# A change to a kernel

A Trainium2 kernel in raw Bass. Each change is traced through the code before it is run; then its result is given, and at the end why.

## The inputs

From the reference program:

~~~python
kernel_name = 'mk_seq_preln_d2_jaxref_r8_997d31'
~~~

The reference program's inputs, by name, type and shape:

~~~text
L0_attn_x: float32 [1, 2048, 256]
L0_attn_Wq: float32 [16, 256, 16]
L0_attn_bq: float32 [16, 16]
L0_attn_Wk: float32 [16, 256, 16]
L0_attn_bk: float32 [16, 16]
L0_attn_Wv: float32 [16, 256, 16]
L0_attn_bv: float32 [16, 16]
L0_attn_Wo: float32 [256, 256]
L0_attn_bo: float32 [256]
L0_ffn_gate_weight: float32 [32, 256]
L0_ffn_gate_up_proj: float32 [32, 192, 256]
L0_ffn_down_proj: float32 [32, 256, 96]
L0_ffn_merge_groups: int32 [32]
L0_ffn_dominant_experts: int32 [8]
L1_attn_Wq: float32 [256, 256]
L1_attn_bq: float32 [256]
L1_attn_Wk: float32 [256, 256]
L1_attn_bk: float32 [256]
L1_attn_Wv: float32 [256, 256]
L1_attn_bv: float32 [256]
L1_attn_Wo: float32 [256, 256]
L1_attn_bo: float32 [256]
L1_ffn_gate_w: float32 [256, 8]
L1_ffn_w1: float32 [8, 256, 128]
L1_ffn_b1: float32 [8, 128]
L1_ffn_w2: float32 [8, 128, 256]
L1_ffn_b2: float32 [8, 256]
L1_ffn_shared_w1: float32 [256, 256]
L1_ffn_shared_b1: float32 [256]
L1_ffn_shared_w2: float32 [256, 256]
L1_ffn_shared_b2: float32 [256]
~~~

## The kernel

This version passes the check below. Parts that the changes do not touch are left out, as marked.

~~~python
from contextlib import ExitStack
import concourse.bass as bass
from concourse import mybir
F32 = mybir.dt.float32
BF16 = mybir.dt.bfloat16
I32 = mybir.dt.int32
U32 = mybir.dt.uint32
ALU = mybir.AluOpType
ACT = mybir.ActivationFunctionType
AX = mybir.AxisListType
P = 128
T = 2048
D = 256
KD = D // P
NT = T // P
TB = 512
NB = T // TB
TPB = TB // P
H = 16
HD = D // H
G = 4
NG = H // G
EPS = 1e-5
NEG = -3.0e38
ONES_PAIR = 1.0019378662109375
R_SLOPE = 0
R_POS = 6
R_QK = 12
R_MAX = R_QK + 6 * HD
KA = R_MAX
KB = R_MAX + 3
Q_PARTS = (0, 0, 0, 1, 1, 2)
K_PARTS = (0, 1, 2, 0, 1, 0)
# ... lines 34 to 40 left out
MMAX = max(M0, M1)
ACC_BANKS = (5, 6)
TR_BANK = 7
SIDE_BANK = 0
HID_BANKS = (1, 2, 3, 4)
O_BANK = 4
A_BANKS = (5, 6, 7)
def pass_a_items():
    blocks = []
    for b in range(NB):
        items = []
        for i in range(TPB * b, TPB * b + TPB):
            keys = (i + 1) * P
            for c in range(keys // TB):
                items += [(i, h, 1, c * TB, TB) for h in range(G)]
            w = keys % TB
            if w:
                n = min(G, TB // w)
                items += [(i, h, n, keys - w, w) for h in range(0, G, n)]
        blocks.append(items)
    return blocks
def pass_b_units():
    return [(b, j, TB - max(0, j - TPB * b) * P) for b in range(NB) for j in range(TPB * (b + 1))]
STACK_DMAS = 18
UNITS = pass_b_units()
NU = len(UNITS)
A_BLOCKS = pass_a_items()
A_STEPS = [s for b in range(NB) for s in [("max", it) for it in A_BLOCKS[b]] + [("row", b)]]
NA = len(A_STEPS)
assert NA % len(A_BANKS) == 0 and NU % 2 == 0
NSTEP = NG * NA
NBLK = NG * NB
ROWS_NS = 6500
OUT_NS = 2000
def schedule():
    order, step_end, exp_end, pv_end, rows_at = [], [], {}, [], []
    pe = dve = act = out_free = 0.0
    def step_ready(n):
        grp, kind = n // NA, A_STEPS[n % NA][0]
        if grp >= 2 and len(pv_end) < (grp - 1) * NU:
            return None
        if kind == "row":
            return step_end[n - 1] + 400
        return step_end[n - 3] + 100 if n >= 3 else 0.0
# ... lines 85 to 88 left out
    for seg in segments:
# ... lines 90 to 92 left out
        while True:
            if seg[0] == "scores":
                ready = exp_end[k - 1, seg[2]] if k else 0.0
                if j == 0:
                    ready = max(ready, rows_at[blk]) if len(rows_at) > blk else None
            else:
                ready = max(exp_end[k, 1], out_free if j == 0 else 0.0)
            n = len(step_end)
            a = step_ready(n) if n < NSTEP else None
            if a is not None and (a <= pe or ready is None or a < ready):
                kind, what = A_STEPS[n % NA]
                cols = what[2] * what[4] if kind == "max" else P
                pe = max(pe, a) + cols * 0.44
                dve = max(dve, pe + 150) + cols * 1.05 + (55 if kind == "max" else 300)
                step_end.append(dve)
                if kind == "row":
                    rows_at.append(dve + ROWS_NS)
                order.append(("step", n))
                continue
            break
# ... lines 113 to 123 left out
        order.append(seg)
    assert len(step_end) == NSTEP
    return order, pe
SCHEDULE, _ = schedule()
def side_order():
    order, waiting = [], None
    for event in SCHEDULE:
        if event[0] == "values":
            if waiting is not None:
                order.append(waiting)
# ... lines 134 to 145 left out
SIDE_ORDER = side_order()
ACC_ORDER = [("out", p) for p in range(NT // 2)] + [("down", p) for p in range(NT // 2)]
EARLY_OUTS = NT // 2 - 2
TAIL_UNIT = NG * NU - TPB * NB + 2
assert all(e[0] != "step" for e in SCHEDULE[SCHEDULE.index(("values", TAIL_UNIT)):])
TR_AFTER = (0, 2)
LN_ORDER = [(0, b) for b in range(NB)] + [(1, 0), (1, 1), (1, 2), (2, 0), (1, 3), (2, 1), (2, 2), (2, 3)] + [(3, b) for b in range(NB)]
def xn_buffer(n, b):
    def buffer(m, c):
        at = LN_ORDER.index((m, c)) - NB * (1 if m else 0)
        return c % 2 if m == 0 else (2, 0, 1)[(at if m < 3 else c) % 3]
    mine = buffer(n, b)
    before = [x for x in LN_ORDER[:LN_ORDER.index((n, b))] if buffer(*x) == mine]
    return mine, before[-1] if before else None
def two_layers(nc, x, wq0, bq0, wk0, bk0, wv0, bv0, wo0, bo0, router0, gate_up0, down0, merge0, dominant0,
               wq1, bq1, wk1, bk1, wv1, bv1, wo1, bo1, router1, w1, b1, w2, b2, sw1, sb1, sw2, sb2,
               slope_parts, expert_of_row, out):
    with ExitStack() as ctx:
        def sb(name, shape, dt=F32):
            return ctx.enter_context(nc.sbuf_tensor(name, shape, dt))
        def sem(name):
            return ctx.enter_context(nc.semaphore(name))
        def sems(name, n):
            return [sem(f"{name}{i}") for i in range(n)]
        psum = ctx.enter_context(nc.psum_tensor("psum", [P, 8, TB], F32))
# ... lines 171 to 173 left out
        q_stack = sb("q_stack", [P, 2, NB, G, TB], BF16)
        k_stack = sb("k_stack", [P, 2, G, T], BF16)
# ... lines 176 to 237 left out
        iota_e = work[0:3 * E1, 1024:1024 + E1 * H1].rearrange("p (e c) -> p e c", e=E1)
        slope_q = k_stack[0:3 * H, 0, 0, :]
        slope_k = k_stack[0:3 * H, 0, 1, :]
        zero_rows = k_stack[0:3 * H, 0, 2, :]
        pos_hi = k_stack[0:1, 1, 0, :]
        pos_lo = k_stack[0:1, 1, 1, :]
        q_parts = nc.dram_tensor("q_parts", [3, NG, NB, G, HD, TB], BF16, kind="Internal").ap()
        k_parts = nc.dram_tensor("k_parts", [3, D, T], BF16, kind="Internal").ap()
        slopes_q = nc.dram_tensor("slopes_q", [2, 3, H, TB], BF16, kind="Internal").ap()
        slopes_k = nc.dram_tensor("slopes_k", [2, 3, H, T], BF16, kind="Internal").ap()
        positions = nc.dram_tensor("positions", [2, T], BF16, kind="Internal").ap()
# ... lines 249 to 252 left out
        dom_in = sem("dom_in")
        const_pool = sem("const_pool")
        const_dve = sem("const_dve")
        table_out = sem("table_out")
        fixed_in = sem("fixed_in")
        ln_stat = sems("ln_stat", 4)
        ln_var = sems("ln_var", 4)
# ... lines 260 to 262 left out
        ln_xT = sems("ln_xT", 4)
        pj_mm = sems("pj_mm", 2)
        pj_act = sems("pj_act", 2)
        pj_dve = sems("pj_dve", 2)
        pj_cut = sems("pj_cut", 2)
        pj_parts = sems("pj_parts", 2)
        pj_out = [sems(f"pj_out{l}_", 4) for l in range(2)]
        pj_v = sems("pj_v", 2)
        xb_done = sems("xb_done", 3)
        at_stack = sems("at_stack", 2)
        at_ones = sems("at_ones", 2)
        at_vst = sems("at_vst", 2)
        at_score = sems("at_score", 2)
        at_exp = sems("at_exp", 2)
        at_pv = sems("at_pv", 2)
        at_ofree = sems("at_ofree", 2)
        at_dve = sems("at_dve", 2)
        at_yn = sems("at_yn", 2)
        at_y = [sems(f"at_y{l}_", 2) for l in range(2)]
# ... lines 282 to 295 left out
        hid_mm = sems("hid_mm", 2)
        hid_act = sems("hid_act", 2)
        hid_up = sems("hid_up", 2)
        hid_done = sems("hid_done", 2)
        down_mm = sems("down_mm", 2)
        x_out = sem("x_out")
        SMALL = 19
        MIX_DMAS = 3 * G0 + sum(I0 * g % P + I0 > P for g in range(G0))
        CONST_POOL_1, CONST_POOL = 9, 15
        CONST_DVE_1, CONST_DVE = 3, 7
        A_W = ((wq0, wk0, wv0, wo0), (wq1, wk1, wv1, wo1))
        SIDE = (2 + M0, 3 + E1)
        GATE_ITEMS = (2, 3)
        block = ctx.enter_context(nc.Block())
        @block.sync
        def _(sp):
            xv = x.rearrange("a (i p) c -> p (a i) c", p=P)
            for b in range(NB):
                sp.dma_start(xs[:, b * TPB:(b + 1) * TPB, :], xv[:, b * TPB:(b + 1) * TPB, :]).then_inc(x_in[b], 16)
            def load_attn(l):
                for n, w in enumerate(A_W[l]):
                    sp.dma_start(w_attn[:, n, :, :], w.rearrange("(k p) c -> p k c", p=P)).then_inc(wattn_in[l], 16)
# ... lines 318 to 323 left out
            sp.dma_start(brow[:, 4, :], sb2.rearrange("(a c) -> a c", a=1).broadcast_to([P, D])).then_inc(small_in, 16)
            sp.dma_start(hb[:, 0:E1], b1).then_inc(small_in, 16)
            sp.dma_start(hb[:, E1:M1], sb1).then_inc(small_in, 16)
            sp.dma_start(b2_s[:, :], b2).then_inc(small_in, 16)
# ... lines 328 to 334 left out
            sp.wait_ge(const_dve, CONST_DVE_1)
            sp.wait_ge(const_pool, CONST_POOL_1)
            for l, (tq, tk) in enumerate(((zero_rows, zero_rows), (slope_q, slope_k))):
                sp.dma_start(slopes_q[l].rearrange("r h t -> (r h) t"), tq[:, 0:TB]).then_inc(table_out, 16)
# ... lines 339 to 342 left out
            for r in range(3):
                sp.dma_start(k_stack[R_SLOPE + 2 * r:R_SLOPE + 2 * r + 2, :, :, :].rearrange("a s h t -> a (s h) t"),
                             positions.rearrange("a (b t) -> a b t", b=1).broadcast_to([2, 2 * G, T])).then_inc(fixed_in, 16)
                for par in range(2):
                    for b in range(NB):
                        pos = positions[:, b * TB:(b + 1) * TB].rearrange("a (h t) -> a h t", h=1)
                        sp.dma_start(q_stack[R_POS + 2 * r:R_POS + 2 * r + 2, par, b, :, :], pos.broadcast_to([2, G, TB])).then_inc(fixed_in, 16)
            def load_mix(l):
                if l == 0:
                    sp.wait_ge(dom_in, 16)
                    for g in range(G0):
# ... lines 354 to 358 left out
                        r0 = I0 * g
                        n = min(I0, P - r0 % P)
                        sp.dma_start(down_w[r0 % P:r0 % P + n, r0 // P, :], dn[0:n, :]).then_inc(wmix_in[0], 16)
                        if n < I0:
                            sp.dma_start(down_w[0:I0 - n, r0 // P + 1, :], dn[n:I0, :]).then_inc(wmix_in[0], 16)
                else:
                    for k in range(KD):
                        sp.dma_start(w1_s[:, k, :, :], w1[:, k * P:(k + 1) * P, :].rearrange("e p c -> p e c")).then_inc(wmix_in[1], 16)
                    sp.dma_start(sw1_s, sw1.rearrange("(k p) c -> p k c", p=P)).then_inc(wmix_in[1], 16)
                    sp.dma_start(w2_s[:, 0:E1, :], w2.rearrange("e p c -> p e c")).then_inc(wmix_in[1], 16)
                    sp.dma_start(w2_s[:, E1:M1, :], sw2.rearrange("(k p) c -> p k c", p=P)).then_inc(wmix_in[1], 16)
            def load_stack(l, group):
                hs = slice(group * G, (group + 1) * G)
                par = group % 2
                for r in range(3):
                    sq = slopes_q[l, r, hs, :].rearrange("(a b h) t -> a b (h t)", a=1, b=1).broadcast_to([2, NB, G * TB])
                    sp.dma_start(q_stack[R_SLOPE + 2 * r:R_SLOPE + 2 * r + 2, par, :, :, :].rearrange("a b h t -> a b (h t)"), sq)\
                        .then_inc(at_stack[l], 16)
                    sk = slopes_k[l, r, hs, :].rearrange("(a h) t -> a (h t)", a=1).broadcast_to([2, G * T])
                    sp.dma_start(k_stack[R_POS + 2 * r:R_POS + 2 * r + 2, par, :, :].rearrange("a h t -> a (h t)"), sk)\
                        .then_inc(at_stack[l], 16)
                for n in range(6):
                    rows = slice(R_QK + HD * n, R_QK + HD * n + HD)
                    qv = q_parts[Q_PARTS[n], group:group + 1].rearrange("g b h d t -> d (g b h) t")
                    kv = k_parts[K_PARTS[n]].rearrange("(h d) t -> d h t", d=HD)
                    sp.dma_start(q_stack[rows, par, :, :, :].rearrange("d b h t -> d (b h) t"), qv).then_inc(at_stack[l], 16)
                    sp.dma_start(k_stack[rows, par, :, :], kv[:, hs, :]).then_inc(at_stack[l], 16)
            def store_max(l, blk):
                grp, b = blk // NB, blk % NB
                sp.wait_ge(a_split[l], blk + 1)
                for r in range(3):
                    dst = q_stack[R_MAX + r:R_MAX + r + 1, grp % 2, b, :, :].rearrange("a h c -> a (h c)")
                    sp.dma_start(dst, mrow[:, b % 2, r, :]).then_inc(a_row[l][b % 2], 16)
            def store_y(l, blk):
                grp, b = blk // NB, blk % NB
                r0 = 64 * (grp % 2)
                sp.wait_ge(at_yn[l], blk + 1)
                sp.dma_start(yT[r0:r0 + 64, grp // 2, b * TB:(b + 1) * TB], y_n[0:P:2, b % 2, :]).then_inc(at_y[l][b % 2], 16)
            for l in range(2):
                for n in range(4 * NB):
                    b, which, m = n // 4, n % 4 // 2, n % 2
                    sp.wait_ge(pj_parts[l], n + 1)
                    if which:
                        sp.dma_start(k_parts[:, m * P:(m + 1) * P, b * TB:(b + 1) * TB].rearrange("r p t -> p r t"),
                                     qk_p[:, n % 4, :, :]).then_inc(pj_out[l][n % 4], 16)
                    else:
                        for g in range(2):
                            sp.dma_start(q_parts[:, 2 * m + g, b].rearrange("r h d t -> (h d) r t"),
                                         qk_p[64 * g:64 * g + 64, n % 4, :, :]).then_inc(pj_out[l][n % 4], 16)
                for n in range(4):
                    sp.wait_ge(pj_out[l][n], 16 * (2, 2, 1, 1)[n] * NB)
                if l == 0:
                    sp.wait_ge(const_pool, CONST_POOL)
                load_stack(l, 0)
                for what, n in SIDE_ORDER:
                    if what == "output":
                        store_y(l, n)
                        if n % NB == NB - 1 and n // NB + 2 < NG:
                            load_stack(l, n // NB + 2)
                    elif A_STEPS[n % NA][0] == "row":
                        blk = n // NA * NB + A_STEPS[n % NA][1]
                        store_max(l, blk)
                        if blk == 0:
                            load_stack(l, 1)
                        elif blk == 2:
                            if l == 1:
                                sp.wait_ge(down_mm[0], NT // 2)
# ... lines 426 to 435 left out
        def _(pool):
            pool.memset(ident[:, :], 0.0).then_inc(const_pool, 1)
            pool.memset(tri[:, :], 0.0).then_inc(const_pool, 1)
            pool.memset(zeros[:, :], 0.0).then_inc(const_pool, 1)
            pool.wait_ge(const_pool, 3)
            pool.affine_select(out=ident[:, :], in_=ident[:, :], compare_op=ALU.not_equal, fill=1.0, base=0,
                               pattern=[[-1, P]], channel_multiplier=1).then_inc(const_pool, 1)
            pool.affine_select(out=tri[:, :], in_=tri[:, :], compare_op=ALU.is_ge, fill=NEG, base=0,
                               pattern=[[-1, P]], channel_multiplier=1).then_inc(const_pool, 1)
            pool.iota(pos_hi.rearrange("p (a c) -> p a c", c=8), pattern=[[8, T // 8], [0, 8]], base=0,
                      channel_multiplier=0, allow_small_or_imprecise_dtypes=True).then_inc(const_pool, 1)
            pool.iota(pos_lo.rearrange("p (a c) -> p a c", c=8), pattern=[[0, T // 8], [1, 8]], base=0,
                      channel_multiplier=0, allow_small_or_imprecise_dtypes=True).then_inc(const_pool, 1)
            pool.memset(zero_rows, 0.0).then_inc(const_pool, 1)
            pool.wait_ge(const_pool, 4)
            pool.tensor_copy(ident_bf[:, :], ident[:, :]).then_inc(const_pool, 1)
            def later_constants(b):
                if b == 0:
                    pool.iota(iota8[:, :, :], pattern=[[0, TPB], [1, E1]], base=0, channel_multiplier=0,
                              allow_small_or_imprecise_dtypes=True).then_inc(const_pool, 1)
                    pool.memset(v_stage[:, :, :, :, :, :], 1.0).then_inc(const_pool, 1)
                elif b == 1:
                    pool.memset(k_stack[96:P, :, :, :].rearrange("p s h t -> p (s h t)").bitcast(F32), ONES_PAIR).then_inc(const_pool, 1)
                elif b == 2:
                    pool.iota(iota_g, pattern=[[1, G0], [0, I0]], base=0, channel_multiplier=0,
                              allow_small_or_imprecise_dtypes=True).then_inc(const_pool, 1)
                    pool.wait_ge(const_pool, CONST_POOL_1 + 4)
                    pool.iota(iota_e, pattern=[[1, E1], [0, H1]], base=0, channel_multiplier=0,
                              allow_small_or_imprecise_dtypes=True).then_inc(const_pool, 1)
                else:
                    pool.memset(o_n[:, :], 0.0).then_inc(const_pool, 1)
            def add_row(n, row, b, after, value):
                pool.wait_ge(after, value)
                xv = xs[:, b * TPB:(b + 1) * TPB, :]
                pool.tensor_tensor(xv, xv, brow[:, row:row + 1, :].broadcast_to([P, TPB, D]), ALU.add).then_inc(xb_done[n], 1)
            def stage_v(l, grp):
                pool.tensor_copy(v_stage[:, grp % 2, :, :, :, 0],
                                 v_all[:, :, grp * G * HD:(grp + 1) * G * HD].rearrange("p i (h d) -> p i h d", d=HD)).then_inc(at_vst[l], 1)
            def split_max(l, n):
                b = A_STEPS[n % NA][1]
                blk = n // NA * NB + b
                s = b % 2
                base = 4 * blk
# ... lines 479 to 490 left out
            for l in range(2):
                if l == 0:
                    pool.wait_ge(small_in, 16 * SMALL)
                for b in range(NB):
                    for n in range(4 * b, 4 * b + 4):
                        pool.wait_ge(pj_cut[l], n + 1)
                        pool.tensor_tensor(qk_p[:, n % 4, 2, :], qk_r[:, n % 2, :], qk_p[:, n % 4, 1, :], ALU.subtract).then_inc(pj_parts[l], 1)
                    if l == 0:
                        pool.wait_ge(pj_parts[0], 4 * (b + 1))
                        later_constants(b)
                        pool.wait_ge(const_pool, CONST_POOL_1 + (2, 3, 5, 6)[b])
                pool.wait_ge(pj_v[l], NT)
                stage_v(l, 0)
                stage_v(l, 1)
                for b in range(NB):
                    add_row(l, 2 * l + 1, b, ln_xn[2 * l], TPB * (b + 1))
                for what, n in SIDE_ORDER:
                    if what == "output":
                        grp = n // NB + 2
                        if n % NB == NB - 1 and grp < NG:
                            pool.wait_ge(at_pv[l], (grp - 1) * NU)
                            stage_v(l, grp)
                    elif A_STEPS[n % NA][0] == "row":
                        split_max(l, n)
                if l == 1:
# ... lines 516 to 518 left out
        def _(act):
            def ln_block(n, b):
                act.wait_ge(ln_var[n], b + 1)
                act.activation(lnt[:, 1, :], lnt[:, 0, :], ACT.Sqrt).then_inc(ln_root[n], 1)
            def ln_evac_part(n, b, k):
                act.wait_ge(ln_tr[n], KD * b + k + 1)
                act.activation(xT[:, k, b * TB:(b + 1) * TB], psum[:, TR_BANK, :], ACT.Copy).then_inc(ln_xT[n], 1)
            def ln_evac(n, b):
                for k in range(KD):
                    ln_evac_part(n, b, k)
            def project(l, b):
                for n in range(4):
                    which, m = n // 2, n % 2
                    count = 4 * b + n
                    bank = psum[:, HID_BANKS[n], :]
                    bias = (bcol4 if which == 0 else bcol)[:, l, which, m:m + 1]
                    scale = 0.25 if which == 0 else 1.0
                    act.wait_ge(pj_mm[l], count + 1)
                    if count >= 2:
                        act.wait_ge(pj_dve[l], count - 1)
                    if count >= 4:
                        act.wait_ge(pj_out[l][n], 16 * (2, 2, 1, 1)[n] * b)
                    act.activation(qk_p[:, count % 4, 0, :], bank, ACT.Identity, bias=bias, scale=scale).then_inc(pj_act[l], 1)
                    act.activation(qk_f[:, count % 2, :], bank, ACT.Identity, bias=bias, scale=scale).then_inc(pj_act[l], 1)
            for l in range(2):
# ... lines 544 to 548 left out
                for b in range(NB):
                    if l == 0 and b + 1 < NB:
                        ln_evac(0, b + 1)
                    if l == 0 and b + 2 < NB:
                        ln_block(0, b + 2)
                    if l == 1 and b == 0:
                        ln_block(2, NB - 1)
                    if l == 1 and b == 1:
                        ln_evac(2, NB - 1)
                    project(l, b)
                for k in range(NG * NU):
                    w = UNITS[k % NU][2]
                    for hh in range(2):
                        act.wait_ge(at_score[l], 2 * k + hh + 1)
                        if hh == 0 and k >= 2:
                            act.wait_ge(at_pv[l], k - 1)
                        act.activation(probs[:, (2 * k + hh) % 4, :, 0:w], psum[:, 2 * hh:2 * hh + 2, 0:w], ACT.Exp).then_inc(at_exp[l], 1)
                def hidden_rows(b):
# ... lines 567 to 575 left out
                    else:
                        for m in range(M1):
# ... lines 578 to 585 left out
                            else:
                                act.activation(hidden[:, m, :], bank, ACT.Gelu, bias=hb[:, m:m + 1]).then_inc(hid_act[1], 1)
                            if b + 1 < NB and m - 2 in TR_AFTER:
                                ln_evac_part(3, b + 1, TR_AFTER.index(m - 2))
                def route(b):
                    if l == 0:
                        act.wait_ge(side_free[0], GATE_ITEMS[0] * b + 1)
                        act.activation(rt[:, 1, :, :], rt[:, 0, :, :], ACT.Exp).then_inc(r_exp[l], 1)
                    else:
                        act.wait_ge(r_soft[1], b + 1)
                        act.activation(rsmall[:, 1, :], rsmall[:, 0, :], ACT.Exp).then_inc(r_exp[l], 1)
# ... lines 597 to 599 left out
                for b in range(NB):
# ... lines 601 to 603 left out
                    if b + 1 < NB:
                        route(b + 1)
                    if l == 0 and b:
                        ln_block(2, b - 1)
                        ln_evac(2, b - 1)
        @block.tensor
        def _(pe):
# ... lines 611 to 623 left out
            def transpose_rows(n, b):
                for k in range(KD):
                    transpose_part(n, b, k)
            def project(l, b):
                if b == 0:
                    pe.wait_ge(wattn_in[l], 64)
                pe.wait_ge(ln_xT[2 * l], KD * (b + 1))
                for n in range(4):
                    which, m = n // 2, n % 2
                    if b:
                        pe.wait_ge(pj_act[l], 2 * (4 * (b - 1) + n + 1))
                    for k in range(KD):
                        last = pe.matmul(psum[:, HID_BANKS[n], :], w_attn[:, which, k, m * P:(m + 1) * P], xT[:, k, b * TB:(b + 1) * TB],
                                         start=(k == 0), stop=(k == KD - 1))
                    last.then_inc(pj_mm[l], 1)
            def project_values(l):
                for n in range(NT // 2):
                    if n < 4:
                        pe.wait_ge(pj_act[l], 2 * (4 * (NB - 1) + n + 1))
                    else:
                        pe.wait_ge(pj_v[l], 2 * (n - 4) + 2)
                    for q in range(2):
                        i = 2 * n + q
                        for k in range(KD):
                            last = pe.matmul(psum[:, HID_BANKS[n % 4], q * D:(q + 1) * D], xT[:, k, i * P:(i + 1) * P], w_attn[:, 2, k, :],
                                             start=(k == 0), stop=(k == KD - 1))
                    last.then_inc(pj_mm[l], 1)
            def step_mm(l, n):
                grp, (kind, what) = n // NA, A_STEPS[n % NA]
                slot = psum[:, A_BANKS[n % 3], :]
                par = grp % 2
                if n >= 3:
                    pe.wait_ge(a_max[l], n - 2)
                if kind == "row":
                    pe.wait_ge(a_nm[l], grp * NB + what + 1)
                    last = pe.transpose(slot[0:G * TPB, 0:P], nmax[:, :, :].rearrange("p h i -> p (h i)"), ident[:, :])
                    last.then_inc(a_mm[l], 1)
                    return
                if n % NA == 0:
                    pe.wait_ge(at_stack[l], (grp + 1) * STACK_DMAS * 16)
                i, h0, nh, s0, w = what
                for h in range(nh):
                    diag = s0 + w == (i + 1) * P
                    dst = slot[:, h * w:(h + 1) * w]
                    last = pe.matmul(dst, q_stack[0:KA, par, i // TPB, h0 + h, i % TPB * P:(i % TPB + 1) * P], k_stack[0:KA, par, h0 + h, s0:s0 + w],
                                     start=True, stop=not diag)
                    if diag:
                        last = pe.matmul(dst[:, w - P:w], ident_bf[:, :], tri[:, :], start=False, stop=True)
                last.then_inc(a_mm[l], 1)
            def scores(l, k, hh):
                grp, (b, j, w) = k // NU, UNITS[k % NU]
                if j == 0 and hh == 0:
                    pe.wait_ge(a_row[l][b % 2], 48 * (grp * 2 + b // 2 + 1))
                if k:
                    pe.wait_ge(at_exp[l], 2 * (k - 1) + hh + 1)
                for h in (2 * hh, 2 * hh + 1):
                    diag = j >= TPB * b
                    last = pe.matmul(psum[:, h, 0:w], k_stack[0:KB, grp % 2, h, j * P:(j + 1) * P], q_stack[0:KB, grp % 2, b, h, TB - w:TB],
                                     start=True, stop=not diag)
                    if diag:
                        last = pe.matmul(psum[:, h, 0:P], tri[:, :], ident_bf[:, :], start=False, stop=True)
                last.then_inc(at_score[l], 1)
            def values(l, k):
                grp, (b, j, w) = k // NU, UNITS[k % NU]
                blk = grp * NB + b
                if j == 0:
                    if blk:
                        pe.wait_ge(at_ofree[l], blk)
                    if b == 0:
                        pe.wait_ge(at_vst[l], grp + 1)
                pe.wait_ge(at_exp[l], 2 * k + 2)
                for h in range(G):
                    last = pe.matmul(psum[32 * h:32 * h + 32, O_BANK, TB - w:TB], v_stage[:, grp % 2, j, h, :, :].rearrange("p d a -> p (d a)"),
                                     probs[:, (2 * k + h // 2) % 4, h % 2, 0:w], start=(j == 0), stop=(j == TPB * (b + 1) - 1),
                                     skip_group_check=True)
                last.then_inc(at_pv[l], 1)
            def out_pair(l, pair):
# ... lines 701 to 704 left out
                if pair >= 2:
                    pe.wait_ge(x_add[l], pair - 1)
                elif pair == 0:
                    pe.wait_ge(a_max[l], NSTEP)
                for q in range(2):
# ... lines 710 to 714 left out
            def logits(l, b):
                pe.wait_ge(ln_xT[2 * l + 1], KD * (b + 1))
                if b:
                    pe.wait_ge(hid_done[l], (M0 if l == 0 else E1) * b)
                ne, w = (E0, r0_s) if l == 0 else (E1, r1_s)
                for q in range(TPB):
                    i = TPB * b + q
                    for k in range(KD):
                        last = pe.matmul(psum[:, SIDE_BANK, q * ne:(q + 1) * ne], xT[:, k, i * P:(i + 1) * P], w[:, k, :],
                                         start=(k == 0), stop=(k == KD - 1))
                last.then_inc(side_mm[l], 1)
            def gate_rows(l, b):
                ne = 3 * (E0 if l == 0 else E1)
                pe.wait_ge(r_gates[l], b + 1)
                pe.wait_ge(side_free[l], GATE_ITEMS[l] * b + 1)
                bank = psum[:, SIDE_BANK, :].bitcast(BF16)
                for q in range(TPB):
                    last = pe.transpose(bank[0:ne, q * P:(q + 1) * P], gparts[:, q, 0:ne], ident_bf[:, :])
                last.then_inc(side_mm[l], 1)
            def gate_rows_exact(b):
                pe.wait_ge(side_free[1], GATE_ITEMS[1] * b + 2)
                for q in range(TPB):
                    last = pe.transpose(psum[0:E1, SIDE_BANK, q * P:(q + 1) * P], rt[:, 5, q, 0:E1], ident[:, :])
                last.then_inc(side_mm[1], 1)
            def spread(l, b, m):
                if m == 0:
                    pe.wait_ge(side_free[l], GATE_ITEMS[l] * (b + 1))
                else:
                    pe.wait_ge(hid_done[l], (M0 if l == 0 else E1) * b + m)
                lhs = spread0[:, m * P:(m + 1) * P] if l == 0 else spread1[:, m * P:(m + 1) * P]
                ne = 3 * (E0 if l == 0 else E1)
                pe.matmul(psum[:, SIDE_BANK, :], lhs, gT[0:ne, :], start=True, stop=True).then_inc(side_mm[l], 1)
# ... lines 747 to 765 left out
            def down_pair(l, b, s):
# ... lines 767 to 770 left out
                for q in range(2):
# ... lines 772 to 775 left out
                    for m in range(mm):
                        last = pe.matmul(dst, hidden[:, m, c0:c0 + P], w[:, m, :], start=(m == 0 and l == 0), stop=(m == mm - 1))
                last.then_inc(down_mm[l], 1)
            pe.wait_ge(const_pool, 4)
            for l in range(2):
                if l == 0:
                    transpose_rows(0, 0)
                for b in range(NB):
                    if l == 0 and b + 1 < NB:
                        transpose_rows(0, b + 1)
                    if l == 1 and b == 1:
                        transpose_rows(2, NB - 1)
                    project(l, b)
                project_values(l)
                pe.wait_ge(pj_act[l], 8 * NB)
                pe.wait_ge(pj_v[l], NT)
                if l == 0:
                    pe.wait_ge(const_pool, CONST_POOL)
                    pe.wait_ge(const_dve, CONST_DVE)
                    pe.wait_ge(fixed_in, 16 * 3 * (1 + 2 * NB))
                for event in SCHEDULE:
                    if event[0] == "step":
                        step_mm(l, event[1])
                    elif event[0] == "scores":
                        scores(l, event[1], event[2])
                    else:
                        values(l, event[1])
                        pair = event[1] - TAIL_UNIT
                        if 0 <= pair < EARLY_OUTS:
                            out_pair(l, pair)
                transpose_rows(2 * l + 1, 0)
                pe.wait_ge(at_exp[l], 2 * NG * NU)
# ... lines 808 to 810 left out
                for b in range(NB):
                    mm = M0 if l == 0 else M1
                    me = M0 if l == 0 else E1
                    hidden_mm(l, b, 0)
                    if l == 0 and b >= 2:
                        transpose_part(2, b - 2, 1)
                    hidden_mm(l, b, 1)
# ... lines 818 to 823 left out
                    for m in range(mm):
                        if m < me:
                            spread(l, b, m)
                        if m + ahead < mm:
                            hidden_mm(l, b, m + ahead)
                        if b + 1 < NB and m in TR_AFTER:
                            transpose_part(2 * l + 1, b + 1, TR_AFTER.index(m))
                    if b + 1 < NB:
# ... lines 832 to 839 left out
                    down_pair(l, b, 1)
                    if l == 0 and b:
                        transpose_part(2, b - 1, 0)
                        if b == NB - 1:
                            transpose_part(2, b - 1, 1)
        @block.vector
        def _(dve):
            V = nc.vector
# ... lines 848 to 861 left out
            def ln_rows(n, b):
# ... lines 863 to 875 left out
                if before is not None:
                    dve.wait_ge(ln_tr[before[0]], KD * (before[1] + 1))
                if n % 2 and b == 1:
                    for par in range(2):
                        dve.wait_ge(at_y[n // 2][par], 16 * NBLK // 2)
                for q in range(TPB):
                    V.tensor_scalar(xn[buf][:, q, :], xs[:, b * TPB + q, :], mv[:, q, 0:1], lnt[:, 3, q:q + 1],
                                    ALU.subtract, ALU.mult).then_inc(ln_xn[n], 1)
            def layer_norm(n, b):
                ln_statistics(n, b)
                ln_rows(n, b)
            def project(l, b):
                for n in range(4):
                    count = 4 * b + n
                    s, r = count % 4, count % 2
                    dve.wait_ge(pj_act[l], 2 * count + 2)
                    if count >= 2:
                        dve.wait_ge(pj_parts[l], count - 1)
                    V.tensor_tensor(qk_r[:, r, :], qk_f[:, r, :], qk_p[:, s, 0, :], ALU.subtract).then_inc(pj_dve[l], 1)
                    dve.wait_ge(pj_dve[l], count + 1)
                    V.tensor_copy(qk_p[:, s, 1, :], qk_r[:, r, :]).then_inc(pj_cut[l], 1)
            def project_values(l):
                for i in range(NT):
                    dve.wait_ge(pj_mm[l], 4 * NB + i // 2 + 1)
                    V.tensor_tensor(v_all[:, i, :], psum[:, HID_BANKS[i // 2 % 4], i % 2 * D:(i % 2 + 1) * D], brow[:, 2 * l, :],
                                    ALU.add).then_inc(pj_v[l], 1)
            def step_max(l, n):
                kind, what = A_STEPS[n % NA]
                slot = psum[:, A_BANKS[n % 3], :]
                if kind == "max":
                    i, h0, nh, s0, w = what
                    dve.wait_ge(a_mm[l], n + 1)
                    V.tensor_reduce(mx[:, h0:h0 + nh, i, s0 // TB], slot[:, 0:nh * w].rearrange("p (h c) -> p h c", h=nh),
                                    AX.X, ALU.max).then_inc(a_max[l], 1)
                else:
                    blk = n // NA * NB + what
                    dve.wait_ge(a_max[l], n)
                    V.tensor_reduce(nmax[:, :, :], mx[:, :, what * TPB:(what + 1) * TPB, :], AX.X, ALU.max,
                                    negate=True).then_inc(a_nm[l], 1)
                    dve.wait_ge(a_mm[l], n + 1)
                    if blk >= 2:
                        dve.wait_ge(a_split[l], blk - 1)
                    V.tensor_copy(mt[:, what % 2, :], slot[0:G * TPB, 0:P]).then_inc(a_max[l], 1)
            def output(l, blk):
                grp, b = blk // NB, blk % NB
                dve.wait_ge(at_pv[l], grp * NU + sum(1 for v in UNITS if v[0] <= b))
                V.transpose(o_t, psum[:, O_BANK, :]).then_inc(at_ofree[l], 1)
                dve.wait_ge(at_ofree[l], blk + 1)
# ... lines 924 to 933 left out
            def add_acc(l, kind, pair):
                if kind == "out":
                    dve.wait_ge(acc_mm[l], pair + 1)
                    dve.wait_ge(xb_done[l], NB)
                else:
                    dve.wait_ge(down_mm[l], pair + 1)
                    if l == 1:
                        dve.wait_ge(xb_done[2], pair // 2 + 1)
                xv = xs[:, 2 * pair:2 * pair + 2, :]
                V.tensor_tensor(xv, psum[:, ACC_BANKS[pair % 2], :].rearrange("p (i c) -> p i c", i=2), xv, ALU.add).then_inc(x_add[l], 1)
            def bc(a, w):
                return a.rearrange("p (q a) -> p q a", a=1).broadcast_to([P, TPB, w])
            def step(l, ins):
                count[l] += 1
                ins.then_inc(r_dve[l], 1)
                dve.wait_ge(r_dve[l], count[l])
            count = [0, 0]
            def cut_gates(l, b, src, ne):
                rest = rt[:, 4, :, 0:ne]
                gp = lambda r: gparts[:, :, r * ne:(r + 1) * ne]
                step(l, V.tensor_copy(gp(0), src))
                step(l, V.tensor_tensor(rest, src, gp(0), ALU.subtract))
                step(l, V.tensor_copy(gp(1), rest))
                step(l, V.tensor_tensor(rest, rest, gp(1), ALU.subtract))
                V.tensor_copy(gp(2), rest).then_inc(r_gates[l], 1)
            def route0(b):
                lg = psum[:, SIDE_BANK, 0:TPB * E0].rearrange("p (q e) -> p q e", q=TPB)
                dve.wait_ge(side_mm[0], SIDE[0] * b + 1)
                step(0, V.tensor_reduce(rsmall[:, 0, :], lg, AX.X, ALU.max))
                V.tensor_tensor(rt[:, 0, :, :], lg, bc(rsmall[:, 0, :], E0), ALU.subtract).then_inc(side_free[0], 1)
                dve.wait_ge(r_exp[0], b + 1)
# ... lines 965 to 979 left out
            def route1(b):
# ... lines 981 to 1000 left out
                step(1, V.tensor_tensor(first, iota8[:, :, :], bc(rsmall[:, 4, :], E1), ALU.is_equal))
                step(1, V.tensor_tensor(second, iota8[:, :, :], bc(rsmall[:, 5, :], E1), ALU.is_equal))
                step(1, V.tensor_tensor(first, first, bc(rsmall[:, 3, :], E1), ALU.mult))
                step(1, V.tensor_tensor(second, second, bc(rsmall[:, 6, :], E1), ALU.mult))
                if b:
                    dve.wait_ge(side_mm[1], SIDE[1] * (b - 1) + 3)
                step(1, V.tensor_tensor(rt[:, 5, :, 0:E1], first, second, ALU.add))
                cut_gates(1, b, rt[:, 5, :, 0:E1], E1)
            def mixture(l, b):
# ... lines 1010 to 1020 left out
                for m in range(me):
# ... lines 1022 to 1029 left out
                    src = act_up if l == 0 else act_out
                    if m == 0 and b:
                        dve.wait_ge(down_mm[l], 2 * b)
                    dve.wait_ge(side_mm[l], first + m + 1)
                    V.tensor_tensor(hidden[:, m, :], psum[:, SIDE_BANK, :], src[:, q % 2, :], ALU.mult).then_inc(hid_done[l], 1)
            def first_constants():
                dve.wait_ge(small_in, 16 * SMALL)
                V.tensor_scalar(bcol4[:, :, :, :], bcol[:, :, :, :], 0.25, None, ALU.mult).then_inc(const_dve, 1)
                dve.wait_ge(const_pool, CONST_POOL_1)
                V.tensor_scalar(slope_q, zero_rows, slope_c[:, 0:1], None, ALU.add).then_inc(const_dve, 1)
                V.tensor_scalar(slope_k, zero_rows, slope_c[:, 0:1], None, ALU.subtract).then_inc(const_dve, 1)
            def later_constants():
                V.memset(mx[:, :, :, :], NEG).then_inc(const_dve, 1)
                V.tensor_copy(merge_f[:, :], merge_i[:, :]).then_inc(const_dve, 1)
                dve.wait_ge(const_pool, CONST_POOL)
                dve.wait_ge(const_dve, CONST_DVE_1 + 2)
                V.tensor_scalar(spread1[:, :], iota_e.rearrange("p e c -> p (e c)"), erow[:, 0:1], None, ALU.is_equal).then_inc(const_dve, 1)
                V.tensor_scalar(spread0[:, :], iota_g.rearrange("p e c -> p (e c)"), merge_f[:, 0:1], None, ALU.is_equal).then_inc(const_dve, 1)
                dve.wait_ge(const_dve, CONST_DVE)
            for l in range(2):
# ... lines 1050 to 1055 left out
                for b in range(NB):
                    if l == 0 and b + 2 < NB:
                        layer_norm(0, b + 2)
                    project(l, b)
                if l == 0:
                    later_constants()
                project_values(l)
                for what, n in SIDE_ORDER:
                    if what == "step":
                        step_max(l, n)
                        continue
                    if n == NBLK - 1:
                        for pair in range(EARLY_OUTS):
                            add_acc(l, "out", pair)
                        layer_norm(2 * l + 1, 0)
                    output(l, n)
                route = (route0, route1)[l]
                route(0)
                for b in range(NB):
# ... lines 1075 to 1080 left out
                    if b + 1 < NB:
                        route(b + 1)
                    if l == 0 and b:
                        layer_norm(2, b - 1)
                    add_acc(l, "down", 2 * b)
                    add_acc(l, "down", 2 * b + 1)
def slope_constants():
    import math
    import numpy as np
    start = 2 ** (-2 ** (-(math.log2(H) - 3)))
    s = np.array([start * start ** i for i in range(H)], np.float32)
    parts = []
    for _ in range(3):
        top = (s.view(np.uint32) & np.uint32(0xFFFF0000)).view(np.float32)
        parts.append(top)
        s = s - top
    return np.stack(parts, 0).reshape(3 * H, 1).copy()
def kernel(**inputs):
# ... lines 1099 to 1102 left out
    def a(name):
        return _np.asarray(inputs[name])
    def column(v):
        return v.reshape(-1, P).T
    def heads_in(w):
        return w.transpose(1, 0, 2).reshape(D, D)
    arrays = [
# ... lines 1110 to 1122 left out
        ("router1", a("L1_ffn_gate_w")),
        ("w1", a("L1_ffn_w1")), ("b1", column(a("L1_ffn_b1"))), ("w2", a("L1_ffn_w2")), ("b2", a("L1_ffn_b2")),
        ("sw1", a("L1_ffn_shared_w1")), ("sb1", column(a("L1_ffn_shared_b1"))),
        ("sw2", a("L1_ffn_shared_w2")), ("sb2", a("L1_ffn_shared_b2")),
# ... lines 1127 to 1131 left out
    for name, v in arrays:
        v = _np.ascontiguousarray(v)
        sent[name] = v
        args.append(nc.dram_tensor(name, v.shape, _mybir.dt.from_np(v.dtype), kind="ExternalInput").ap())
    args.append(nc.dram_tensor("out", (1, T, D), _mybir.dt.float32, kind="ExternalOutput").ap())
# ... lines 1137 to 1140 left out
~~~

## The check

Each version is built for the chip and then run in the instruction-level simulator with its race detector on. The run must end, and the outputs must be finite and agree with the reference within bounds. A version can fail by a data race, a semaphore race, a deadlock, NaN or inf, wrong values, a read of memory that it has not written, or a refusal by the build. The simulator fills memory that was never written with NaN and refuses most reads of bytes that still belong to an earlier tile.

## Change 1, to the kernel above

~~~diff
--- before.py
+++ after.py
@@ -62,12 +62,14 @@
 def pass_b_units():
     return [(b, j, TB - max(0, j - TPB * b) * P) for b in range(NB) for j in range(TPB * (b + 1))]
 STACK_DMAS = 18
+REST_DMAS = 12
 UNITS = pass_b_units()
 NU = len(UNITS)
 A_BLOCKS = pass_a_items()
 A_STEPS = [s for b in range(NB) for s in [("max", it) for it in A_BLOCKS[b]] + [("row", b)]]
 NA = len(A_STEPS)
 assert NA % len(A_BANKS) == 0 and NU % 2 == 0
+EARLY = len(A_BLOCKS[0])
 NSTEP = NG * NA
 NBLK = NG * NB
 ROWS_NS = 6500
@@ -269,6 +271,7 @@
         pj_out = [sems(f"pj_out{l}_", 4) for l in range(2)]
         pj_v = sems("pj_v", 2)
         xb_done = sems("xb_done", 3)
+        at_first = sems("at_first", 2)
         at_stack = sems("at_stack", 2)
         at_ones = sems("at_ones", 2)
         at_vst = sems("at_vst", 2)
@@ -302,6 +305,7 @@
         SMALL = 19
         MIX_DMAS = 3 * G0 + sum(I0 * g % P + I0 > P for g in range(G0))
         CONST_POOL_1, CONST_POOL = 9, 15
+        CONST_POOL_ONES = 10
         CONST_DVE_1, CONST_DVE = 3, 7
         A_W = ((wq0, wk0, wv0, wo0), (wq1, wk1, wv1, wo1))
         SIDE = (2 + M0, 3 + E1)
@@ -367,22 +371,28 @@
                     sp.dma_start(sw1_s, sw1.rearrange("(k p) c -> p k c", p=P)).then_inc(wmix_in[1], 16)
                     sp.dma_start(w2_s[:, 0:E1, :], w2.rearrange("e p c -> p e c")).then_inc(wmix_in[1], 16)
                     sp.dma_start(w2_s[:, E1:M1, :], sw2.rearrange("(k p) c -> p k c", p=P)).then_inc(wmix_in[1], 16)
-            def load_stack(l, group):
+            def load_slopes(l, group, signal):
                 hs = slice(group * G, (group + 1) * G)
                 par = group % 2
                 for r in range(3):
                     sq = slopes_q[l, r, hs, :].rearrange("(a b h) t -> a b (h t)", a=1, b=1).broadcast_to([2, NB, G * TB])
                     sp.dma_start(q_stack[R_SLOPE + 2 * r:R_SLOPE + 2 * r + 2, par, :, :, :].rearrange("a b h t -> a b (h t)"), sq)\
-                        .then_inc(at_stack[l], 16)
+                        .then_inc(signal, 16)
                     sk = slopes_k[l, r, hs, :].rearrange("(a h) t -> a (h t)", a=1).broadcast_to([2, G * T])
                     sp.dma_start(k_stack[R_POS + 2 * r:R_POS + 2 * r + 2, par, :, :].rearrange("a h t -> a (h t)"), sk)\
-                        .then_inc(at_stack[l], 16)
+                        .then_inc(signal, 16)
+            def load_parts(group, b0, b1, signal):
+                hs = slice(group * G, (group + 1) * G)
+                par = group % 2
                 for n in range(6):
                     rows = slice(R_QK + HD * n, R_QK + HD * n + HD)
-                    qv = q_parts[Q_PARTS[n], group:group + 1].rearrange("g b h d t -> d (g b h) t")
+                    qv = q_parts[Q_PARTS[n], group, b0:b1].rearrange("b h d t -> d (b h) t")
                     kv = k_parts[K_PARTS[n]].rearrange("(h d) t -> d h t", d=HD)
-                    sp.dma_start(q_stack[rows, par, :, :, :].rearrange("d b h t -> d (b h) t"), qv).then_inc(at_stack[l], 16)
-                    sp.dma_start(k_stack[rows, par, :, :], kv[:, hs, :]).then_inc(at_stack[l], 16)
+                    sp.dma_start(q_stack[rows, par, b0:b1, :, :].rearrange("d b h t -> d (b h) t"), qv).then_inc(signal, 16)
+                    sp.dma_start(k_stack[rows, par, :, b0 * TB:b1 * TB], kv[:, hs, b0 * TB:b1 * TB]).then_inc(signal, 16)
+            def load_stack(l, group):
+                load_slopes(l, group, at_stack[l])
+                load_parts(group, 0, NB, at_stack[l])
             def store_max(l, blk):
                 grp, b = blk // NB, blk % NB
                 sp.wait_ge(a_split[l], blk + 1)
@@ -405,11 +415,16 @@
                         for g in range(2):
                             sp.dma_start(q_parts[:, 2 * m + g, b].rearrange("r h d t -> (h d) r t"),
                                          qk_p[64 * g:64 * g + 64, n % 4, :, :]).then_inc(pj_out[l][n % 4], 16)
+                    if n == 3:
+                        for m in range(4):
+                            sp.wait_ge(pj_out[l][m], 16 * (2, 2, 1, 1)[m])
+                        if l == 0:
+                            sp.wait_ge(const_pool, CONST_POOL_ONES)
+                        load_parts(0, 0, 1, at_first[l])
+                        load_slopes(l, 0, at_first[l])
                 for n in range(4):
                     sp.wait_ge(pj_out[l][n], 16 * (2, 2, 1, 1)[n] * NB)
-                if l == 0:
-                    sp.wait_ge(const_pool, CONST_POOL)
-                load_stack(l, 0)
+                load_parts(0, 1, NB, at_stack[l])
                 for what, n in SIDE_ORDER:
                     if what == "output":
                         store_y(l, n)
@@ -449,20 +464,21 @@
             pool.memset(zero_rows, 0.0).then_inc(const_pool, 1)
             pool.wait_ge(const_pool, 4)
             pool.tensor_copy(ident_bf[:, :], ident[:, :]).then_inc(const_pool, 1)
+            pool.wait_ge(const_pool, CONST_POOL_1)
+            pool.memset(k_stack[96:P, :, :, :].rearrange("p s h t -> p (s h t)").bitcast(F32), ONES_PAIR).then_inc(const_pool, 1)
+            pool.wait_ge(const_pool, CONST_POOL_ONES)
             def later_constants(b):
-                if b == 0:
+                if b == 1:
                     pool.iota(iota8[:, :, :], pattern=[[0, TPB], [1, E1]], base=0, channel_multiplier=0,
                               allow_small_or_imprecise_dtypes=True).then_inc(const_pool, 1)
                     pool.memset(v_stage[:, :, :, :, :, :], 1.0).then_inc(const_pool, 1)
-                elif b == 1:
-                    pool.memset(k_stack[96:P, :, :, :].rearrange("p s h t -> p (s h t)").bitcast(F32), ONES_PAIR).then_inc(const_pool, 1)
                 elif b == 2:
                     pool.iota(iota_g, pattern=[[1, G0], [0, I0]], base=0, channel_multiplier=0,
                               allow_small_or_imprecise_dtypes=True).then_inc(const_pool, 1)
                     pool.wait_ge(const_pool, CONST_POOL_1 + 4)
                     pool.iota(iota_e, pattern=[[1, E1], [0, H1]], base=0, channel_multiplier=0,
                               allow_small_or_imprecise_dtypes=True).then_inc(const_pool, 1)
-                else:
+                elif b == 3:
                     pool.memset(o_n[:, :], 0.0).then_inc(const_pool, 1)
             def add_row(n, row, b, after, value):
                 pool.wait_ge(after, value)
@@ -498,7 +514,7 @@
                     if l == 0:
                         pool.wait_ge(pj_parts[0], 4 * (b + 1))
                         later_constants(b)
-                        pool.wait_ge(const_pool, CONST_POOL_1 + (2, 3, 5, 6)[b])
+                        pool.wait_ge(const_pool, CONST_POOL_1 + (1, 3, 5, 6)[b])
                 pool.wait_ge(pj_v[l], NT)
                 stage_v(l, 0)
                 stage_v(l, 1)
@@ -648,6 +664,8 @@
                             last = pe.matmul(psum[:, HID_BANKS[n % 4], q * D:(q + 1) * D], xT[:, k, i * P:(i + 1) * P], w_attn[:, 2, k, :],
                                              start=(k == 0), stop=(k == KD - 1))
                     last.then_inc(pj_mm[l], 1)
+                    for step in range(2 * n, min(2 * n + 2, EARLY)):
+                        step_mm(l, step)
             def step_mm(l, n):
                 grp, (kind, what) = n // NA, A_STEPS[n % NA]
                 slot = psum[:, A_BANKS[n % 3], :]
@@ -659,8 +677,10 @@
                     last = pe.transpose(slot[0:G * TPB, 0:P], nmax[:, :, :].rearrange("p h i -> p (h i)"), ident[:, :])
                     last.then_inc(a_mm[l], 1)
                     return
-                if n % NA == 0:
-                    pe.wait_ge(at_stack[l], (grp + 1) * STACK_DMAS * 16)
+                if n == 0:
+                    pe.wait_ge(at_first[l], STACK_DMAS * 16)
+                elif n == EARLY + 1 or n and n % NA == 0:
+                    pe.wait_ge(at_stack[l], (grp * STACK_DMAS + REST_DMAS) * 16)
                 i, h0, nh, s0, w = what
                 for h in range(nh):
                     diag = s0 + w == (i + 1) * P
@@ -786,16 +806,19 @@
                     if l == 1 and b == 1:
                         transpose_rows(2, NB - 1)
                     project(l, b)
+                if l == 0:
+                    pe.wait_ge(const_pool, CONST_POOL_ONES)
+                    pe.wait_ge(fixed_in, 16 * 3 * (1 + 2 * NB))
                 project_values(l)
                 pe.wait_ge(pj_act[l], 8 * NB)
                 pe.wait_ge(pj_v[l], NT)
                 if l == 0:
                     pe.wait_ge(const_pool, CONST_POOL)
                     pe.wait_ge(const_dve, CONST_DVE)
-                    pe.wait_ge(fixed_in, 16 * 3 * (1 + 2 * NB))
                 for event in SCHEDULE:
                     if event[0] == "step":
-                        step_mm(l, event[1])
+                        if event[1] >= EARLY:
+                            step_mm(l, event[1])
                     elif event[0] == "scores":
                         scores(l, event[1], event[2])
                     else:
@@ -896,6 +919,9 @@
                     V.tensor_copy(qk_p[:, s, 1, :], qk_r[:, r, :]).then_inc(pj_cut[l], 1)
             def project_values(l):
                 for i in range(NT):
+                    if i and i % 2 == 0:
+                        for step in range(i - 2, min(i, EARLY)):
+                            step_max(l, step)
                     dve.wait_ge(pj_mm[l], 4 * NB + i // 2 + 1)
                     V.tensor_tensor(v_all[:, i, :], psum[:, HID_BANKS[i // 2 % 4], i % 2 * D:(i % 2 + 1) * D], brow[:, 2 * l, :],
                                     ALU.add).then_inc(pj_v[l], 1)
@@ -1062,7 +1088,8 @@
                 project_values(l)
                 for what, n in SIDE_ORDER:
                     if what == "step":
-                        step_max(l, n)
+                        if n >= EARLY:
+                            step_max(l, n)
                         continue
                     if n == NBLK - 1:
                         for pair in range(EARLY_OUTS):
~~~

### Trace

1. The hunks in order.
 - Constants: `REST_DMAS = 12`, `EARLY = len(A_BLOCKS[0])`, `CONST_POOL_ONES = 10`; new semaphores `at_first`, one per layer.
 - SP: `load_stack` is split into `load_slopes` (6 DMAs) and `load_parts` (12 DMAs, block range b0:b1). After projection store n == 3, block 0 parts and slopes load on `at_first`. After all stores, blocks 1 to 3 load on `at_stack`.
 - Pool: the ones memset of `k_stack[96:P]` moves to the front, iota8 and v_stage move to b == 1, and the wait tuple changes.
 - PE: early `step_mm` calls sit inside `project_values`, the stack waits change, and the fixed_in wait moves earlier. The main loop skips steps below EARLY.
 - DVE: `step_max` is interleaved in `project_values`, and the main loop skips the same steps.

2. Value of EARLY. Block 0: i=0 has w=128, n=4, one item; i=1 has w=256, n=2, two items; i=2 has w=384, n=1, four items; i=3 has keys=512, one full chunk, four items. EARLY = 11. Step 11 is ("row", 0) and step 12 opens block 1. Block b has 16b+11 items, so NA = 140 + 4 = 144, divisible by 3.

3. Are the early steps each issued once? PE: `range(2 * n, min(2 * n + 2, EARLY))` gives n=0: 0,1; n=3: 6,7; n=5: 10; n=6 and n=7: empty. DVE: i=2 gives 0,1; i=8 gives 6,7; i=12 gives 10; i=14 is empty. That is eleven on both, and the main loops start at 11. `step_mm` is defined later in the same function but before its first call.

4. Deadlock in the interleave? PE step k follows value pair k//2 and waits `a_max >= k-2`. Step 7 (after pair 3) needs max 4, which DVE runs at i=6, after values 0 to 5 from pairs 0 to 2, already issued. Pair 4 waits `pj_v >= 2`, met at i=1. Pair 7 waits pj_v >= 8, met at i=7; DVE before that needs steps 0 to 5, all issued by pair 2. No cycle. Step 0 needs only SP's early loads, and SP issues them after stores 0 to 3 without waiting for PE value work.

5. Pool counts. Three memsets, two selects, two iotas, zero_rows and ident_bf make 9. The ones memset makes 10, b=1 makes 12, b=2 makes 13 and 14, b=3 makes 15. The waits 10, 12, 14, 15 match (1,3,5,6), and the inner `CONST_POOL_1 + 4` = 13 is met by iota_g. The memset writes rows 96 to 127 and load_parts overwrites up to row 107; SP waits for 10 first in layer 0. The memset touches neither slope_q, slope_k nor zero_rows (rows 0 to 47) nor the position rows, and it writes SBUF in fp32 form as before. This closes.

6. Are block 0's DRAM parts present? Stores 0 and 1 have two DMAs each, stores 2 and 3 one; the waits 32, 32, 16, 16 are full counts, taken before SP issues any later store on those semaphores. The reads cover q_parts group 0, b=0 and k_parts columns 0:512, and later stores write b >= 1. Slopes in DRAM: lines 339 to 342 are left out, but the printed fixed_in DMAs overwrite k_stack rows 0 to 5, where the tables are staged, and `table_out` exists for that step. Nothing printed changes it.

7. Is writing the stacks early safe from an alias? fixed_in writes rows 6 to 11 of q_stack and 0 to 5 of k_stack over all columns, and these persist through both layers, so an alias over full partitions is excluded. In layer 1, pj_out[1] follows DVE, ACT and PE project(1,0), after every layer 0 score matmul.

8. Banks 5, 6, 7 during project_values. Bank 7: `project(l, 3)` waits `ln_xT >= 8`, so every transpose is evacuated. Banks 5 and 6 in layer 1: pair 0 waits `pj_act >= 26`; ACT reached that through pj_dve, which DVE, a strict FIFO, increments after its layer 0 add_acc reads. The bits are reset by start=True. ident_bf and tri precede count 10. The mx memset is in DVE's later_constants, with a const_dve wait, before project_values. Closed.

9. The count on `at_first`: 12 + 6 = 18 DMAs, 288, and `STACK_DMAS * 16` = 288. Nothing else increments at_first[l]. Closed.

10. The count on `at_stack`: load_parts(0, 1, NB) adds 12 x 16 = 192, and each load_stack adds 288. PE waits 192 at n=12, then 480, 768 and 1056 at n = 144, 288 and 432. The totals fit.

11. Can only those twelve DMAs meet the wait for 192? The wait now stands at `n == EARLY + 1`, after step 11. SP runs `load_parts(0, 1, NB, at_stack[l])`, then at the first row event `store_max(l, blk)` and `if blk == 0: load_stack(l, 1)`. store_max(0) waits `a_split[l] >= 1`. That comes from Pool's split, after DVE's copy into mt, after PE step 11's transpose. None of these depends on PE's step 12 wait. SP never waits on at_stack either.

12. Follow it. PE completes step 11 and moves towards `pe.wait_ge(at_stack[0], 192)`. DVE, Pool and SP can proceed independently, and SP issues load_stack(0, 1) on the same at_stack[0]. Up to 288 further increments are then unordered with that wait. Suppose one block 1 to 3 DMA has landed on only some engines, leaving the sum at 184. Eight engine completions from load_stack(0, 1) bring it to 192, and step 12 reads k_stack and q_stack before the rest has landed. The Trainium skill's DMA page warns of exactly this: two DMAs in flight sharing a semaphore can satisfy a count meant for the earlier one, and completion is not FIFO per issuing engine.

13. Was this ordered before? The old wait for 288 stood at n == 0, and load_stack(l, 1) depended on step 11 behind it, so its increments followed the wait. Moving the wait past the row step removed that order. The same arises in layer 1.

14. Later groups: load_stack(l, 2) follows store_y(3), which follows group 0's values. Whether the wait at n=144 precedes them rests on schedule, partly left out, and the change does not move it. Scores of block 0 are covered by the at_first wait and a_row; those of block 1 come after step 12.

15. Weighing: loop counts, banks, constants and staging hold. The certain weakness is the wait for 192 in step_mm at n=12, which the group 1 stack DMAs can also meet, with no ordering path. In time the twelve DMAs may well finish first, so the values may come out right, but the ordering is missing on every schedule. The forecast is a semaphore race at that wait in layer 0; a data race on the stack rows is the same fault seen from memory.

Verdict before the run: it fails with a semaphore race (chance of passing: 14 in 100).

### Result

The version failed with a semaphore race.

~~~text
SemaphoreRace: SP (I-199) increments semaphore 163:at_stack0 from 192 to 208 and is not ordered after PE (I-3517)'s wait for it >= 192, which can be met by SP (I-183) (incremented it to 16), SP (I-184) (incremented it to 32), SP (I-185) (incremented it to 48), SP (I-186) (incremented it to 64), SP (I-187) (incremented it to 80), SP (I-188) (incremented it to 96), SP (I-189) (incremented it to 112), SP (I-190) (incremented it to 128), SP (I-191) (incremented it to 144), SP (I-192) (incremented it to 160), SP (I-193) (incremented it to 176), SP (I-194) (incremented it to 192) and also by SP (I-184) (incremented it to 32), SP (I-185) (incremented it to 48), SP (I-186) (incremented it to 64), SP (I-187) (incremented it to 80), SP (I-188) (incremented it to 96), SP (I-189) (incremented it to 112), SP (I-190) (incremented it to 128), SP (I-191) (incremented it to 144), SP (I-192) (incremented 
~~~

## Trying a fix

Step 12 found this: I-183 to I-194 are the twelve rest loads behind PE I-3517's wait for 192 on `at_stack0`, and I-199 begins `load_stack(0, 1)`. The message is cut. Waiting before row step 11 restores order in both layers without another semaphore.

~~~diff
--- before.py
+++ after.py
@@ -673,4 +673,6 @@
                 if n >= 3:
                     pe.wait_ge(a_max[l], n - 2)
+                if n == EARLY:
+                    pe.wait_ge(at_stack[l], REST_DMAS * 16)
                 if kind == "row":
                     pe.wait_ge(a_nm[l], grp * NB + what + 1)
@@ -680,5 +682,5 @@
                 if n == 0:
                     pe.wait_ge(at_first[l], STACK_DMAS * 16)
-                elif n == EARLY + 1 or n and n % NA == 0:
+                elif n % NA == 0:
                     pe.wait_ge(at_stack[l], (grp * STACK_DMAS + REST_DMAS) * 16)
                 i, h0, nh, s0, w = what
~~~

Group 1's loads follow `a_split`, DVE's copy of step 11, its transpose and now the wait for 192. The twelve awaited loads need only projection stores, so no cycle appears. Later totals stay 480, 768 and 1056, and the wait before group 1 keeps its place in the schedule. The remaining risk is a second fault from early stack writes or the interleaved steps, since left-out lines hold some aliases. That weighs less than the closed order. Chance of passing: 84 in 100.

The patched version passed the check.

The pass confirms that the wait at `n == EARLY` closes the race; the patched version was not run on a chip. It cures the fault and keeps the early loads and early steps, but row step 11 can no longer overlap the twelve loads. A separate semaphore for them would be another place to mend. That I-199 begins `load_stack(0, 1)` follows from the printed SP code: after I-194 come the wait and the three DMAs of `store_max(0, 0)`, and then its first load. That this load follows `a_split` is printed too, in `store_max`; that `a_split` rises only after DVE's copy of step 11 rests on the left-out lines of `split_max`.

## Why change 1 failed

For a wait for at least a count, an increment that it did not count is safe when ordered after the wait, or after the increments that the wait counted; here it was ordered after neither. The rule is that of the check's semaphore race test.

Before the change the wait for all of group 0's loads stood at `n % NA == 0`, ahead of the row step, so `load_stack(l, 1)` could only follow it.

A chip is exposed too, by the page that step 12 cites. Stale stack rows in this kernel: not run.

The trace in hindsight. Steps 11 to 13 decided it, and they hold. The recount agrees: EARLY is 11, NA is 144, the first wait is 192, the later ones 480, 768 and 1056, and the total is 192 + 3 × 288 = 1056. Step 6 leaned on left-out lines for the slope tables, step 11 on the unprinted increment of `a_split` in split_max, and step 14 left the later groups to the schedule. The patched version keeps the early loads, early steps and Pool counts, and its pass settles in the simulator the doubts of steps 4 to 8 and of step 14.

To carry over. When a counted DMA wait is moved later on the consumer's queue, check whether work now ahead of it releases further DMAs on the same semaphore. If so, and nothing orders their increments after the wait or after the increments that it counts, the count no longer identifies the earlier DMAs, even when the totals fit.
